# A change to a kernel

A Trainium2 kernel in raw Bass. Each change is traced through the code before it is run; then its result is given, and at the end why.

## The inputs

The reference program's inputs, by name, type and shape:

~~~text
x: float32 [8, 128, 512]
ctx_4096: float32 [8, 128, 512]
mask_BxSxS2_ff1: float32 [8, 128, 128]
g_xattn: float32 [2]
g_ffn: float32 [2]
L0_ffn_w_gate: float32 [1376, 512]
L0_ffn_w_up: float32 [1376, 512]
L0_ffn_w_down: float32 [512, 1376]
L1_xattn_wq: float32 [512, 4096]
L1_xattn_wk: float32 [512, 1024]
L1_xattn_wv: float32 [512, 1024]
L1_xattn_wo: float32 [4096, 512]
L1_ffn_W_base: float32 [512, 512]
L1_ffn_b_base: float32 [512]
L1_ffn_W_router: float32 [8, 512]
L1_ffn_b_router: float32 [8]
L1_ffn_lora_A: float32 [8, 512, 16]
L1_ffn_lora_B: float32 [8, 16, 512]
~~~

## The kernel

This version passes the check below. Parts that the changes do not touch are left out, as marked.

~~~python
from contextlib import ExitStack
import concourse.bass as bass
from concourse import mybir
from concourse.alu_op_type import AluOpType as ALU
ACT = mybir.ActivationFunctionType
F32 = mybir.dt.float32
F32R = mybir.dt.float32r
BF16 = mybir.dt.bfloat16
FP8 = mybir.dt.float8e4
I32 = mybir.dt.int32
AX_X = mybir.AxisListType.X
P = 128
B = 8
S = 128
T = B * S
D = 512
C = D // P
HQ, G, DH = 32, 8, 128
R = HQ // G
HALF = T // 2
INTER = 1376
IC = -(-INTER // P)
ILAST = INTER - (IC - 1) * P
BLK = 32
E, RANK = 8, 16
# ... lines 26 to 31 left out
def build(nc, x, ctx_in, mask, g_xattn, g_ffn, w_gate, w_up, w_down, wq, wk, wv, wo,
# ... lines 33 to 36 left out
    root = ExitStack()
    with root:
        def sem(name):
            return root.enter_context(nc.semaphore(name))
        def alloc(stack, name, shape, dt):
            return stack.enter_context(nc.sbuf_tensor(name, shape, dt))
        def bank(stack, name, shape, dt):
            return stack.enter_context(nc.psum_tensor(name, shape, dt))
        tab = alloc(root, "tab", [P, 3, P], F32)
        ident, cos_t, sin_t = tab[:, 0, :], tab[:, 1, :], tab[:, 2, :]
        ident16 = alloc(root, "ident16", [P, P], BF16)
        gates = alloc(root, "gates", [P, 4], F32)
        tg = alloc(root, "tg", [P, 4], F32)
        neg_half = alloc(root, "neg_half", [P, 1], F32)
        x_res = alloc(root, "x_res", [P, B, D], F32)
        mask_lim = alloc(root, "mask_lim", [P, B, S], F32)
        xT_hi = alloc(root, "xT_hi", [P, C, T], F32R)
# ... lines 54 to 59 stand in the diff
        rn = alloc(root, "rn", [P, 2, 2], F32)
        xn = alloc(root, "xn", [P, D], F32)
        kt_sb = raw0[:, 0:2 * T].rearrange("p (a t) -> p a t", a=2)
        v_sb = raw0[:, 2 * T:4 * T].rearrange("p (a b d) -> p a b d", a=2, b=B)
        wb_raw = raw1[:, 0:C * D].rearrange("p (c n) -> p c n", c=C)
        wq_raw = raw1[:, C * D:2 * C * D].rearrange("p (h c n) -> p h c n", h=R, c=C)
        s_kv = [sem("s_kv0"), sem("s_kv1")]
        s_wqraw = [sem(f"s_wqraw{h}") for h in range(R)]
        s_dw = sem("s_dw")
        def load_wq(sp, g, h):
            sp.dma_start(wq_raw[:, h, :, :],
                         wq[:, bass.ds((g * R + h) * DH, DH)].rearrange("(c p) n -> p c n", p=P)).then_inc(s_wqraw[h], 16)
        def load_kv_heads(sp, par, g):
# ... lines 73 to 78 stand in the diff
        s_tg, s_const = sem("s_tg"), sem("s_const")
        s_dve = sem("s_dve")
        s_var, s_root, s_rstd, s_applied = sem("s_var"), sem("s_root"), sem("s_rstd"), sem("s_applied")
        def product3(pe, out_ap, lhs, rhs, start=True, stop=True):
            pe.matmul(out_ap, lhs[0], rhs[0], start=start, stop=False)
            pe.matmul(out_ap, lhs[0], rhs[1], start=False, stop=False)
            return pe.matmul(out_ap, lhs[1], rhs[0], start=False, stop=stop)
        def need(eng, s, value):
            if not isinstance(value, int) or value > 0:
                eng.wait_ge(s, value)
# ... lines 89 to 99 left out
        def ln_stats(dve, src, slot=0):
# ... lines 101 to 115 left out
        def ln_apply(act, src, dst, slot=0):
            ln_n[2] += 1
            act.wait_ge(s_rstd, ln_n[2])
            act.activation(dst, src, ACT.Identity, bias=rn[:, slot, 1:2], scale=rn[:, slot, 0:1]).then_inc(s_applied, 1)
        with ExitStack() as mid:
            wguT = alloc(mid, "wguT", [P, 2, C, INTER], BF16)
            wdT = alloc(mid, "wdT", [P, IC, D], BF16)
# ... lines 123 to 142 stand in the diff
                NB = INTER // BLK
# ... lines 144 to 154 left out
                b_k = [bk, bc]
# ... lines 156 to 158 left out
                s_kmm, s_kswap, s_kt1, s_kt2, s_krot = (sem(n) for n in ("s_kmm", "s_kswap", "s_kt1", "s_kt2", "s_krot"))
                s_vmm, s_vev = sem("s_vmm"), sem("s_vev")
                s_kst, s_vst = sem("s_kst"), sem("s_vst")
                s_xT, s_xhi, s_xlo = (sem(n) for n in ("s_xT", "s_xhi", "s_xlo"))
                s_sim, s_max, s_exp, s_pn, s_av, s_res = (sem(n) for n in ("s_sim", "s_max", "s_exp", "s_pn", "s_av", "s_res"))
                s_wraw = [sem(f"s_wraw{i}") for i in range(3)]
                s_wsc, s_wu, s_wr, s_wq, s_wT, s_wTc = (sem(n) for n in ("s_wsc", "s_wu", "s_wr", "s_wq", "s_wT", "s_wTc"))
                blk = st.enter_context(nc.Block())
                NT = IC + C
# ... lines 168 to 177 stand in the diff
                    n = 2 * D if t < IC else INTER
                    return buf[0:tile_rows(t), 0:n].rearrange("p (n k) -> p n k", k=BLK)
                def blocks_of(t):
                    return (2 * D if t < IC else INTER) // BLK
# ... lines 182 to 184 left out
                def _(sp):
# ... lines 186 to 220 left out
                    for t in range(STEPS):
# ... lines 222 to 231 left out
                        if 0 <= u < UNITS:
                            sp.wait_ge(s_krot, u + 1)
                            g, half = 4 * (u // 8) + (u % 8) // 2, u % 2
# ... lines 235 to 240 left out
                def _(pool):
# ... lines 242 to 249 left out
                    for t in range(STEPS):
# ... lines 251 to 254 left out
                        u = t - KV0
# ... lines 256 to 262 stand in the diff
                            pool.tensor_tensor(k_rot[:, :], k_t1[:, :], k_t2[:, :], ALU.add).then_inc(s_krot, 1)
                        if t < NT:
                            pool.wait_ge(s_wr, t + 1)
                            need(pool, s_wT, t - 1)
                            pool.tensor_tensor(w_view(w_q[:, t % 2, :], t), w_view(w_u[:, t % 2, :], t),
                                               scale_view(w_s[:, t % 3, :], t), ALU.mult).then_inc(s_wq, 1)
# ... lines 269 to 331 left out
                def _(dve):
# ... lines 333 to 395 left out
                    for t in range(STEPS):
# ... lines 397 to 437 left out
                        if 0 <= t - 1 < B:
                            dve.wait_ge(s_xhi, t)
                            dve.tensor_tensor(xb_lo[:, :, :], by_chunk(bt[:, :]), xb_hi[:, :, :].bitcast(F32),
                                              ALU.subtract).then_inc(s_xlo, 1)
# ... lines 442 to 448 stand in the diff
                            dve.wait_ge(s_mask, 16 * B)
                            link(dve, dve.tensor_scalar(mask_lim[:, :, :], mask_lim[:, :, :], 0.0, None, ALU.not_equal))
                            dve.tensor_scalar(mask_lim[:, :, :], mask_lim[:, :, :], 0.5, 2.0 * BIG, ALU.subtract, ALU.mult)
# ... lines 452 to 517 left out
            with ExitStack() as st:
# ... lines 519 to 521 left out
                xn2 = alloc(st, "xn2", [P, D], F32)
# ... lines 523 to 531 left out
                i_q = alloc(st, "i_q", [P, INTER], BF16)
                i_qT = alloc(st, "i_qT", [P, 2, IC, P], BF16)
                gu = [[bank(st, f"b_gu{i}{j}", [P, 512], F32) for j in range(2)] for i in range(2)]
                bit = [bank(st, f"b_it{i}", [P, 1024], BF16) for i in range(2)]
                bxt = bit[1][:, 512:1024]
                bn2 = bank(st, "b_n2", [P, 512], F32)
                bd = bank(st, "b_d", [P, 512], F32)
                NTL = [(0, 512), (512, 512), (1024, INTER - 1024)]
                s_xsc, s_xw, s_x8, s_isc, s_iw, s_i8 = (
                    sem(n) for n in ("s_xsc", "s_xw", "s_x8", "s_isc", "s_iw", "s_i8"))
                s_xq, s_xqT, s_xqTc = sem("s_xq"), sem("s_xqT"), sem("s_xqTc")
                s_gu, s_sil, s_mul = sem("s_gu"), sem("s_sil"), sem("s_mul")
# ... lines 544 to 549 stand in the diff
                    return B + min(b + 5, B) + b + 1
                def to_blocks(ap):
                    return ap.rearrange("p (n k) -> p n k", k=BLK)
                def over_block(sc, j, n):
                    return sc[:, j, :].unsqueeze(2).broadcast_to([P, n // BLK, BLK])
# ... lines 555 to 561 left out
                def _(pool):
# ... lines 563 to 575 left out
                    def inner_back(b):
                        pool.wait_ge(s_i8, b + 1)
                        need(pool, s_iqT, b)
                        pool.tensor_tensor(to_blocks(i_q[:, :]), to_blocks(i_8[:, :]), over_block(is_, 1, INTER),
                                           ALU.mult).then_inc(s_iq, 1)
                    ln_root(pool, 0)
# ... lines 582 to 588 stand in the diff
                            input_units(s + 1)
                            input_back(s + 1)
                        if s + 2 < B:
# ... lines 592 to 598 stand in the diff
                    def exponent_scale(sc):
                        link(dve, dve.tensor_scalar(sc[:, 1, :].bitcast(I32), sc[:, 0, :].bitcast(I32), EXP_BITS, None,
                                                    ALU.bitwise_and))
                        link(dve, dve.tensor_scalar(sc[:, 1, :], sc[:, 1, :], TINY, 16.0, ALU.max, ALU.mult))
# ... lines 603 to 627 left out
                    ln_stats(dve, x_res[:, 1, :], 0)
# ... lines 629 to 634 stand in the diff
                            input_scale(input_max(s + 1))
# ... lines 636 to 650 left out
                        if 2 <= s < B + 2:
                            b = s - 2
                            dve.wait_ge(s_dn, b + 1)
                            dve.scalar_tensor_tensor(x_res[:, b, :], bd[:, :], tg[:, 2:3], x_res[:, b, :],
# ... lines 655 to 660 stand in the diff
                            toks = slice(b * P, (b + 1) * P)
                            dve.tensor_tensor(xT_lo[:, :, toks], by_chunk(bn2[:, :]), xT_hi[:, :, toks].bitcast(F32),
                                              ALU.subtract).then_inc(s_n2lo, 1)
                @blk.scalar
                def _(act):
# ... lines 666 to 668 left out
                    def x_from_psum(b):
                        act.wait_ge(s_xqT, b + 1)
                        need(act, s_gu, 3 * b)
                        act.activation(x_qT[:, :, :], by_chunk(bxt), ACT.Copy).then_inc(s_xqTc, 1)
                    def silu(s, i):
                        o, n = NTL[i]
                        q = 3 * s + i
# ... lines 676 to 681 stand in the diff
                    for s in range(B + 3):
                        if s < B:
                            silu(s, 0)
# ... lines 685 to 710 stand in the diff
                        pe.wait_ge(s_xq, b + 1)
# ... lines 712 to 717 stand in the diff
                            pe.wait_ge(s_xqTc, s + 1)
                            for i, (o, n) in enumerate(NTL):
                                q = 3 * s + i
                                need(pe, s_mul, q - 1)
                                for j in range(2):
                                    for c in range(C):
# ... lines 724 to 768 stand in the diff
            nmax = alloc(st, "nmax", [P, 2, R], F32)
            rsum = alloc(st, "rsum", [P, R], F32)
            rinv = alloc(st, "rinv", [P, R], F32)
            pT = alloc(st, "pT", [P, R, S], F32)
            oT_hi = alloc(st, "oT_hi", [P, 2, R, S], F32R)
            oT_lo = alloc(st, "oT_lo", [P, 2, R, S], F32R)
            b_s = [bank(st, f"c_s{i}", [P, 512], F32) for i in range(2)]
            b_q = [bank(st, f"c_q{i}", [P, 512], F32) for i in range(2)]
            b_pt = bank(st, "c_pt", [P, 512], F32)
# ... lines 778 to 792 stand in the diff
            ra_lo = alloc(st, "ra_lo", [P, C, NRT], F32R)
            lb = alloc(st, "lb", [P, D], F32)
            bias_b = alloc(st, "bias_b", [P, D], F32)
            bias_r = alloc(st, "bias_r", [P, E], F32)
# ... lines 797 to 805 left out
            s_dr, s_da, s_db, s_dbias = (sem(n) for n in ("s_dr", "s_da", "s_db", "s_dbias"))
            s_wbT, s_wbhi, s_wblo, s_rT, s_rTc, s_rahi, s_ralo = (
                sem(n) for n in ("s_wbT", "s_wbhi", "s_wblo", "s_rT", "s_rTc", "s_rahi", "s_ralo"))
# ... lines 809 to 811 left out
            s_out, s_kvec, s_gbias = sem("s_out"), sem("s_kvec"), sem("s_gbias")
# ... lines 813 to 823 left out
            def splits(k, j, last):
                b = j % 8
# ... lines 826 to 833 stand in the diff
                        step(k, j, False)
                for j in range(2, END):
                    step(NWIN - 1, j, True)
            J_NORM, J_TRANS, J_BASE = 10, 11, 12
# ... lines 838 to 842 left out
            def _(sp):
                def load_wo(slot, g, h):
                    sp.dma_start(wo_raw[:, slot, :], wo[bass.ds((g * R + h) * DH, DH), :]).then_inc(s_woraw[slot], 16)
                def query_weights(g, w0):
                    for h in range(R):
                        sp.wait_ge(s_wqlo, w0 - R + h + 1)
                        load_wq(sp, g, h)
                def output_weights(g, w0, h0):
                    for h in (h0, h0 + 1):
                        need(sp, s_wolo, w0 + h - 1)
# ... lines 853 to 860 stand in the diff
                                 lora_A[e].rearrange("(c p) r -> p c r", p=P)).then_inc(s_da, 16)
                sp.dma_start(lb[:, :], lora_B.rearrange("e r o -> (e r) o")).then_inc(s_db, 16)
                sp.dma_start(bias_b[:, :], b_base.rearrange("(a n) -> a n", a=1).broadcast_to([P, D])).then_inc(s_dbias, 16)
                sp.dma_start(bias_r[:, :], b_router.rearrange("(a n) -> a n", a=1).broadcast_to([P, E])).then_inc(s_dbias, 16)
# ... lines 865 to 879 left out
                    sp.dma_start(out[b], x_res[:, b, :]).then_inc(s_out, 16)
# ... lines 881 to 892 stand in the diff
                    pool.tensor_tensor(pn[:, :, :], pr[:, :, :], rinv[:, :].unsqueeze(2).broadcast_to([P, R, S]),
                                       ALU.mult).then_inc(s_nrm, 1)
                def step(k, j, last):
                    n = WIN * k + j
# ... lines 897 to 911 stand in the diff
                pool.memset(going[:, :, 1:E], 1.0).then_inc(s_kvec, 1)
                pool.wait_ge(s_dbias, 32)
                pool.tensor_tensor(bias_b[:, :], bias_b[:, :], tg[:, 3:4].broadcast_to([P, D]), ALU.mult).then_inc(s_gbias, 1)
                pool.wait_ge(s_gbias, 1)
# ... lines 916 to 932 stand in the diff
                    for h in range(R):
# ... lines 934 to 942 left out
                def step(k, j, last):
# ... lines 944 to 947 left out
                        ln_apply(act, x_res[:, b, :], xn[:, :])
# ... lines 949 to 955 stand in the diff
                        back(n - 1)
# ... lines 957 to 963 stand in the diff
                        act.activation(ra_hi[:, :, :], ra[:, :, :], ACT.Copy).then_inc(s_rahi, 1)
                    if b is not None:
                        act.wait_ge(s_n3T, b + 1)
# ... lines 967 to 1008 stand in the diff
                    dve.tensor_tensor(sc_m[:, :, :], by_chunk(b_s[par][:, :]),
                                      mask_lim[:, b, :].unsqueeze(1).broadcast_to([P, R, S]), ALU.min).then_inc(s_msk, 1)
# ... lines 1011 to 1022 left out
                def residual(m, par, b):
                    dve.wait_ge(s_o, m + 1)
                    dve.scalar_tensor_tensor(x_res[:, b, :], b_o[par][:, :], tg[:, 1:2], x_res[:, b, :],
                                             ALU.mult, ALU.add).then_inc(s_acc, 1)
                def step(k, j, last):
# ... lines 1028 to 1041 stand in the diff
                    if last and j == J_BASE:
                        dve.wait_ge(s_rahi, 1)
                        dve.tensor_tensor(ra_lo[:, :, :], ra[:, :, :], ra_hi[:, :, :].bitcast(F32),
                                          ALU.subtract).then_inc(s_ralo, 1)
# ... lines 1046 to 1052 stand in the diff
                        dve.wait_ge(s_acc, n - 2 + 3)
                        ln_stats(dve, x_res[:, j - J_NORM, :])
# ... lines 1055 to 1062 left out
                def input_lo(b):
                    dve.wait_ge(s_n3hi, b + 1)
                    toks = slice(b * P, (b + 1) * P)
# ... lines 1066 to 1076 left out
                def sparsemax(g):
# ... lines 1078 to 1104 left out
                    for i in range(2):
                        lg = b_lg[2 * g + i][:, 0:2 * NRT].rearrange("p (b n) -> p b n", b=2)
                        for b in range(2):
# ... lines 1108 to 1129 stand in the diff
            def _(pe):
                def scores(n, par, b, g2, q_ready, kv_ready):
                    pe.wait_ge(s_qrot, q_ready)
                    pe.wait_ge(s_kv[g2], kv_ready)
                    for h in range(R):
# ... lines 1135 to 1148 stand in the diff
                        last = pe.transpose(b_pt[:, h * S:(h + 1) * S], pn[:, h, :], ident)
# ... lines 1150 to 1162 left out
                def step(k, j, last):
# ... lines 1164 to 1172 left out
                    if bb is not None and j <= WIN:
# ... lines 1174 to 1180 stand in the diff
                        project(n - 2, j % 2, (j - 2) // 8 % 2, 8 * k + 4 * ((j - 2) // 8) + 4)
# ... lines 1182 to 1208 left out
                def logits(g):
                    pe.wait_ge(s_ralo, 1)
                    pe.wait_ge(s_olo, G * B)
                    for i in range(GRP):
                        b = GRP * g + i
                        pe.wait_ge(s_n3lo, b + 1)
                        toks = slice(b * P, (b + 1) * P)
# ... lines 1216 to 1225 left out
                def lora(b):
                    pe.wait_ge(s_hTc, b // GRP + 1)
                    pe.wait_ge(s_db, 16)
# ... lines 1229 to 1248 stand in the diff
                for b in range(GRP, B):
# ... lines 1250 to 1276 left out
~~~

## The check

Each version is built for the chip and then run in the instruction-level simulator with its race detector on. The run must end, and the outputs must be finite and agree with the reference within bounds. A version can fail by a data race, a semaphore race, a deadlock, NaN or inf, wrong values, a read of memory that it has not written, or a refusal by the build. The simulator fills memory that was never written with NaN and refuses most reads of bytes that still belong to an earlier tile. The race detector takes semaphore waits and drains, with what follows from them, as order. Queue order serves between TensorE's matmuls and transposes, except in the row-tile case below; on another engine it does not order a compute instruction's write after an earlier compute instruction's read, whatever the distance. It also counts as data races, when nothing orders them, two engines on one PSUM bank and 32-partition quadrant, reads included; two matmuls from different row tiles of one tiling mode into one bank and quadrant; and two Pool instructions in which different Q7 cores both read or both write the same 16 partitions, the cores being counted from each operand's start partition. A wait on an engine's compute instruction covers its earlier compute instructions. Most reads of SBUF or PSUM bytes last written under another tensor's name are refused, padding included.

## Change 1, to the kernel above

~~~diff
--- before.py
+++ after.py
@@ -54,6 +54,12 @@
         xT_lo = alloc(root, "xT_lo", [P, C, T], F32R)
         raw0 = alloc(root, "raw0", [P, B * D], F32)
         raw1 = alloc(root, "raw1", [P, 2 * C * 512], F32)
+        split0 = alloc(root, "split0", [P, 2, C * 512], F32R)
+        split1 = alloc(root, "split1", [P, 2, C * 512], F32R)
+        raw2 = alloc(root, "raw2", [P, 3, INTER], F32)
+        r_swap = alloc(root, "r_swap", [P, HALF], F32)
+        r_cos = alloc(root, "r_cos", [P, HALF], F32)
+        r_sin = alloc(root, "r_sin", [P, HALF], F32)
         stats = alloc(root, "stats", [P, 2, 6], F32)
         mv = alloc(root, "mv", [P, 2, 2], F32)
         ve = alloc(root, "ve", [P, 2, 2], F32)
@@ -73,6 +79,48 @@
             sp.dma_start(kt_sb[:, par, :], kt_dram[bass.ds(g, 1), :, :].rearrange("a p t -> p (a t)")).then_inc(s_kv[par], 16)
             sp.dma_start(v_sb[:, par, :, :], v_dram[:, :, bass.ds(g * DH, DH)].rearrange("b p d -> p b d"))\
               .then_inc(s_kv[par], 16)
+        wq_hi = split0[:, 0, :].rearrange("p (h c n) -> p h c n", h=R, c=C)
+        wq_lo = split0[:, 1, :].rearrange("p (h c n) -> p h c n", h=R, c=C)
+        qT = raw2[:, :, :].rearrange("p a n -> p (a n)")[:, 0:2 * R * HALF].rearrange(
+            "p (a h t) -> p a h t", a=2, h=R)
+        s_wqhi, s_wqlo = sem("s_wqhi"), sem("s_wqlo")
+        s_qmm, s_qswap, s_qt1, s_qt2, s_qrot = (sem(n) for n in ("s_qmm", "s_qswap", "s_qt1", "s_qt2", "s_qrot"))
+        def by_seq(ap):
+            return ap.rearrange("p (b s) -> p b s", s=S)
+        def over_seqs(tab_ap):
+            return tab_ap.unsqueeze(1).broadcast_to([P, B // 2, S])
+        def wq_split_hi(act, w, h):
+            act.wait_ge(s_wqraw[h], 4 * (w - h) + 16)
+            act.activation(wq_hi[:, h, :, :], wq_raw[:, h, :, :], ACT.Copy).then_inc(s_wqhi, 1)
+        def wq_split_lo(dve, w, h):
+            dve.wait_ge(s_wqhi, w + 1)
+            dve.tensor_tensor(wq_lo[:, h, :, :], wq_raw[:, h, :, :], wq_hi[:, h, :, :].bitcast(F32),
+                              ALU.subtract).then_inc(s_wqlo, 1)
+        def queries(pe, u, dst, half, h, w):
+            pe.wait_ge(s_wqlo, w)
+            need(pe, s_qt1, u - 1)
+            toks = slice(half * HALF, (half + 1) * HALF)
+            for c in range(C):
+                last = product3(pe, dst[:, :], (wq_hi[:, h, c, :], wq_lo[:, h, c, :]),
+                                (xT_hi[:, c, toks], xT_lo[:, c, toks]), c == 0, c == C - 1)
+            last.then_inc(s_qmm, 1)
+        def swap(act, u, src):
+            act.wait_ge(s_qmm, u + 1)
+            need(act, s_qt2, u)
+            act.activation(r_swap[0:64, :], src[64:128, :], ACT.Copy)
+            act.activation(r_swap[64:128, :], src[0:64, :], ACT.Copy).then_inc(s_qswap, 1)
+        def sin_part(pool, u):
+            pool.wait_ge(s_qswap, u + 1)
+            need(pool, s_qrot, u)
+            pool.tensor_tensor(by_seq(r_sin[:, :]), by_seq(r_swap[:, :]), over_seqs(sin_t), ALU.mult).then_inc(s_qt2, 1)
+        def cos_part(dve, u, src):
+            dve.wait_ge(s_qswap, u + 1)
+            need(dve, s_qrot, u)
+            dve.tensor_tensor(by_seq(r_cos[:, :]), by_seq(src[:, :]), over_seqs(cos_t), ALU.mult).then_inc(s_qt1, 1)
+        def rotate(dve, u, half, h):
+            dve.wait_ge(s_qt1, u + 1)
+            dve.wait_ge(s_qt2, u + 1)
+            dve.tensor_tensor(qT[:, half, h, :], r_cos[:, :], r_sin[:, :], ALU.add).then_inc(s_qrot, 1)
         s_tab, s_gates, s_mask = sem("s_tab"), sem("s_gates"), sem("s_mask")
         s_x = [sem(f"s_x{b}") for b in range(B)]
         s_ctx = [sem(f"s_ctx{b}") for b in range(B)]
@@ -123,20 +171,18 @@
             with ExitStack() as st:
                 ctx_sb = raw0[:, :].rearrange("p (b d) -> p b d", b=B)
                 kv_raw = raw1[:, :].rearrange("p (j c n) -> p j c n", j=2, c=C)
-                kv_hi = alloc(st, "kv_hi", [P, 2, C, 512], F32R)
-                kv_lo = alloc(st, "kv_lo", [P, 2, C, 512], F32R)
+                kv_hi = split0[:, :, :].rearrange("p j (c n) -> p j c n", c=C)
+                kv_lo = split1[:, :, :].rearrange("p j (c n) -> p j c n", c=C)
                 xb_hi = alloc(st, "xb_hi", [P, C, P], F32R)
                 xb_lo = alloc(st, "xb_lo", [P, C, P], F32R)
                 sim_p = alloc(st, "sim_p", [P, P], F32)
                 sim_n = alloc(st, "sim_n", [P, P], F32)
                 sm = alloc(st, "sm", [P, 4], F32)
-                k_swap = alloc(st, "k_swap", [P, HALF], F32)
-                k_t1 = alloc(st, "k_t1", [P, HALF], F32)
-                k_t2 = alloc(st, "k_t2", [P, HALF], F32)
+                k_swap, k_t1, k_t2 = r_swap, r_cos, r_sin
                 k_rot = alloc(st, "k_rot", [P, HALF], F32)
                 v_out = alloc(st, "v_out", [P, 512], F32)
                 WQ = INTER
-                w_raw = alloc(st, "w_raw", [P, 3, WQ], F32)
+                w_raw = raw2
                 w_u = alloc(st, "w_u", [P, 2, WQ], F32)
                 w_m = alloc(st, "w_m", [P, WQ], F32)
                 w_q = alloc(st, "w_q", [P, 2, WQ], BF16)
@@ -168,10 +214,6 @@
                 UNITS = 16
                 KV0 = 2
                 STEPS = UNITS + KV0
-                def by_batch(buf):
-                    return buf[:, :].rearrange("p (b s) -> p b s", s=S)
-                def over_batches(tab_ap):
-                    return tab_ap.unsqueeze(1).broadcast_to([P, B // 2, S])
                 def tile_rows(t):
                     return ILAST if t == IC - 1 else P
                 def w_view(buf, t, k=None):
@@ -256,7 +298,7 @@
                         if 0 <= u < UNITS:
                             pool.wait_ge(s_kswap, u + 1)
                             need(pool, s_krot, u)
-                            pool.tensor_tensor(by_batch(k_t2), by_batch(k_swap), over_batches(sin_t), ALU.mult).then_inc(s_kt2, 1)
+                            pool.tensor_tensor(by_seq(k_t2[:, :]), by_seq(k_swap[:, :]), over_seqs(sin_t), ALU.mult).then_inc(s_kt2, 1)
                             pool.wait_ge(s_kt2, u + 1)
                             pool.wait_ge(s_kt1, u + 1)
                             need(pool, s_kst, 16 * u)
@@ -442,7 +484,7 @@
                         if 0 <= u < UNITS:
                             dve.wait_ge(s_kswap, u + 1)
                             need(dve, s_krot, u)
-                            dve.tensor_tensor(by_batch(k_t1), by_batch(b_k[u % 2]), over_batches(cos_t), ALU.mult).then_inc(s_kt1, 1)
+                            dve.tensor_tensor(by_seq(k_t1[:, :]), by_seq(b_k[u % 2][:, :]), over_seqs(cos_t), ALU.mult).then_inc(s_kt1, 1)
                             if u == 7:
                                 split_kv_lo(1)
                         if t == 3:
@@ -544,6 +586,10 @@
                 s_iq, s_iqT, s_iqTc, s_dn, s_res1 = (sem(n) for n in ("s_iq", "s_iqT", "s_iqTc", "s_dn", "s_res1"))
                 s_n2T, s_n2hi, s_n2lo = (sem(n) for n in ("s_n2T", "s_n2hi", "s_n2lo"))
                 blk = st.enter_context(nc.Block())
+                b_u = [gu[0][0], gu[0][1], gu[1][0], gu[1][1]]
+                UNITS_AT = {B: (0, 1), B + 1: (2,), B + 2: (3,)}
+                def units_at(s):
+                    return UNITS_AT.get(s, ())
                 def input_norms(b):
                     return B + b + 1 + max(b - 4, 0)
                 def output_norms(b):
@@ -582,7 +628,9 @@
                     ln_root(pool, 0)
                     input_units(0)
                     input_back(0)
-                    for s in range(B + 2):
+                    for s in range(B + 3):
+                        for u in units_at(s)[0:1]:
+                            sin_part(pool, u)
                         if 1 <= s <= B:
                             inner_back(s - 1)
                         if s + 1 < B:
@@ -592,7 +640,9 @@
                             ln_root(pool, 0)
                         if s < B:
                             inner_units(s)
-                        if s >= 2:
+                        for u in units_at(s)[1:]:
+                            sin_part(pool, u)
+                        if 2 <= s < B + 2:
                             ln_root(pool, 1)
                 @blk.vector
                 def _(dve):
@@ -629,6 +679,8 @@
                     input_scale(input_max(0))
                     input_round(0)
                     for s in range(B + 3):
+                        for u in units_at(s)[0:1]:
+                            cos_part(dve, u, b_u[u])
                         if 1 <= s <= B:
                             inner_round(s - 1)
                         if s + 1 < B:
@@ -655,6 +707,12 @@
                                                      ALU.mult, ALU.add).then_inc(s_res1, 1)
                             dve.wait_ge(s_res1, b + 1)
                             ln_stats(dve, x_res[:, b, :], 1)
+                        if B - R <= s < B:
+                            wq_split_lo(dve, s - B + R, s - B + R)
+                        for i, u in enumerate(units_at(s)):
+                            if i:
+                                cos_part(dve, u, b_u[u])
+                            rotate(dve, u, 0, u)
                         if s >= 3:
                             b = s - 3
                             dve.wait_ge(s_n2hi, b + 1)
@@ -676,6 +734,14 @@
                         act.wait_ge(s_gu, q + 1)
                         need(act, s_mul, q - 1)
                         act.activation(sil[:, q % 2, 0:n], gu[q % 2][0][:, 0:n], ACT.Silu).then_inc(s_sil, 1)
+                    def inner_from_psum(b):
+                        act.wait_ge(s_iqT, b + 1)
+                        need(act, s_dn, b - 1)
+                        act.activation(i_qT[:, b % 2, 0:8, :], bit[0][:, :].rearrange("p (c s) -> p c s", c=8), ACT.Copy)
+                        act.activation(i_qT[:, b % 2, 8:10, :], bit[1][:, 0:256].rearrange("p (c s) -> p c s", c=2),
+                                       ACT.Copy)
+                        act.activation(i_qT[0:ILAST, b % 2, 10, :], bit[1][0:ILAST, 256:384],
+                                       ACT.Copy).then_inc(s_iqTc, 1)
                     input_norm(0)
                     input_norm(1)
                     x_from_psum(0)
@@ -685,26 +751,25 @@
                         if s >= 3:
                             need(act, s_n2T, s - 3)
                             ln_apply(act, x_res[:, s - 3, :], xn2[:, :], 1)
+                        for u in units_at(s):
+                            swap(act, u, b_u[u])
                         if s < B:
                             silu(s, 1)
                             silu(s, 2)
-                        if 1 <= s <= B:
-                            b = s - 1
-                            act.wait_ge(s_iqT, b + 1)
-                            need(act, s_dn, b - 1)
-                            act.activation(i_qT[:, b % 2, 0:8, :], bit[0][:, :].rearrange("p (c s) -> p c s", c=8), ACT.Copy)
-                            act.activation(i_qT[:, b % 2, 8:10, :], bit[1][:, 0:256].rearrange("p (c s) -> p c s", c=2),
-                                           ACT.Copy)
-                            act.activation(i_qT[0:ILAST, b % 2, 10, :], bit[1][0:ILAST, 256:384],
-                                           ACT.Copy).then_inc(s_iqTc, 1)
+                        if 1 <= s < B:
+                            inner_from_psum(s - 1)
                         if s + 2 < B:
                             input_norm(s + 2)
                         if s + 1 < B:
                             x_from_psum(s + 1)
+                        if B - R <= s < B:
+                            wq_split_hi(act, s - B + R, s - B + R)
                         if s >= 3:
                             b = s - 3
                             act.wait_ge(s_n2T, b + 1)
                             act.activation(xT_hi[:, :, b * P:(b + 1) * P], by_chunk(bn2[:, :]), ACT.Copy).then_inc(s_n2hi, 1)
+                        if s == B:
+                            inner_from_psum(B - 1)
                 @blk.tensor
                 def _(pe):
                     def transpose_x(b):
@@ -712,6 +777,27 @@
                         for c in range(C):
                             last = pe.transpose(bxt[:, c * P:(c + 1) * P], x_q[:, c * P:(c + 1) * P], ident16[:, :])
                         last.then_inc(s_xqT, 1)
+                    def transpose_inner(b):
+                        pe.wait_ge(s_iq, b + 1)
+                        need(pe, s_iqTc, b)
+                        for i in range(IC):
+                            n = ILAST if i == IC - 1 else P
+                            last = pe.transpose(bit[i // 8][0:n, (i % 8) * P:(i % 8 + 1) * P],
+                                                i_q[:, i * P:i * P + n], ident16[:, :])
+                        last.then_inc(s_iqT, 1)
+                    def down(b):
+                        pe.wait_ge(s_iqTc, b + 1)
+                        need(pe, s_res1, b)
+                        for i in range(IC):
+                            n = ILAST if i == IC - 1 else P
+                            last = pe.matmul(bd[:, :], i_qT[0:n, b % 2, i, :], wdT[0:n, i, :], start=(i == 0), stop=(i == IC - 1))
+                        last.then_inc(s_dn, 1)
+                    def transpose_output(b):
+                        pe.wait_ge(s_applied, output_norms(b))
+                        need(pe, s_n2lo, b)
+                        for c in range(C):
+                            last = pe.transpose(bn2[:, c * P:(c + 1) * P], xn2[:, c * P:(c + 1) * P], ident)
+                        last.then_inc(s_n2T, 1)
                     transpose_x(0)
                     for s in range(B + 3):
                         if s < B:
@@ -724,45 +810,27 @@
                                         last = pe.matmul(gu[q % 2][j][:, 0:n], x_qT[:, c, :], wguT[:, j, c, o:o + n],
                                                          start=(c == 0), stop=(c == C - 1))
                                 last.then_inc(s_gu, 1)
-                        if 1 <= s <= B:
-                            b = s - 1
-                            pe.wait_ge(s_iq, b + 1)
-                            need(pe, s_iqTc, b)
-                            for i in range(IC):
-                                n = ILAST if i == IC - 1 else P
-                                last = pe.transpose(bit[i // 8][0:n, (i % 8) * P:(i % 8 + 1) * P],
-                                                    i_q[:, i * P:i * P + n], ident16[:, :])
-                            last.then_inc(s_iqT, 1)
+                        for u in units_at(s):
+                            pe.wait_ge(s_mul, 3 * B)
+                            pe.wait_ge(s_n2lo, B // 2)
+                            queries(pe, u, b_u[u], 0, u, u + 1)
+                        if 1 <= s < B:
+                            transpose_inner(s - 1)
                         if 2 <= s < B + 2:
-                            b = s - 2
-                            pe.wait_ge(s_iqTc, b + 1)
-                            need(pe, s_res1, b)
-                            for i in range(IC):
-                                n = ILAST if i == IC - 1 else P
-                                last = pe.matmul(bd[:, :], i_qT[0:n, b % 2, i, :], wdT[0:n, i, :], start=(i == 0), stop=(i == IC - 1))
-                            last.then_inc(s_dn, 1)
+                            down(s - 2)
                         if s >= 3:
-                            b = s - 3
-                            pe.wait_ge(s_applied, output_norms(b))
-                            need(pe, s_n2lo, b)
-                            for c in range(C):
-                                last = pe.transpose(bn2[:, c * P:(c + 1) * P], xn2[:, c * P:(c + 1) * P], ident)
-                            last.then_inc(s_n2T, 1)
+                            transpose_output(s - 3)
+                        if s == B:
+                            transpose_inner(s - 1)
                         if s + 1 < B:
                             need(pe, s_iqTc, s)
                             transpose_x(s + 1)
         with ExitStack() as st:
             WIN = 16
             NWIN = G * B // WIN
-            wq_hi = alloc(st, "wq_hi", [P, R, C, DH], F32R)
-            wq_lo = alloc(st, "wq_lo", [P, R, C, DH], F32R)
             wo_raw = alloc(st, "wo_raw", [P, 2, D], F32)
             wo_hi = alloc(st, "wo_hi", [P, 2, R, D], F32R)
             wo_lo = alloc(st, "wo_lo", [P, 2, R, D], F32R)
-            qT = alloc(st, "qT", [P, 2, R, HALF], F32)
-            q_swap = alloc(st, "q_swap", [P, HALF], F32)
-            q_t1 = alloc(st, "q_t1", [P, HALF], F32)
-            q_t2 = alloc(st, "q_t2", [P, HALF], F32)
             sc_m = alloc(st, "sc_m", [P, R, S], F32)
             pr = alloc(st, "pr", [P, R, S], F32)
             pn = alloc(st, "pn", [P, R, S], F32)
@@ -778,15 +846,14 @@
             b_ot = bank(st, "c_ot", [P, 512], F32)
             b_o = [bank(st, f"c_o{i}", [P, 512], F32) for i in range(2)]
             s_woraw = [sem("s_woraw0"), sem("s_woraw1")]
-            s_wqhi, s_wqlo, s_wohi, s_wolo = (sem(n) for n in ("s_wqhi", "s_wqlo", "s_wohi", "s_wolo"))
-            s_qmm, s_qswap, s_qt1, s_qt2, s_qrot = (sem(n) for n in ("s_qmm", "s_qswap", "s_qt1", "s_qt2", "s_qrot"))
+            s_wohi, s_wolo = sem("s_wohi"), sem("s_wolo")
             s_sc, s_msk, s_mx0, s_mx, s_ex, s_ri, s_nrm = (sem(n) for n in ("s_sc", "s_msk", "s_mx0", "s_mx", "s_ex", "s_ri", "s_nrm"))
             s_pT, s_pTc, s_oT, s_ohi, s_olo, s_o, s_acc = (sem(n) for n in ("s_pT", "s_pTc", "s_oT", "s_ohi", "s_olo", "s_o", "s_acc"))
             ER = E * RANK
             NRT = E + ER
             GRP = B // 2
-            wb_hi = alloc(st, "wb_hi", [P, C, D], F32R)
-            wb_lo = alloc(st, "wb_lo", [P, C, D], F32R)
+            wb_hi = split1[:, 0, :].rearrange("p (c n) -> p c n", c=C)
+            wb_lo = split1[:, 1, :].rearrange("p (c n) -> p c n", c=C)
             wr_raw = alloc(st, "wr_raw", [E, D], F32)
             ra = alloc(st, "ra", [P, C, NRT], F32)
             ra_hi = alloc(st, "ra_hi", [P, C, NRT], F32R)
@@ -826,8 +893,10 @@
                 more = not (last and j >= 8)
                 return (8 * k + 4 * (j // 8 + 1), b - 1 if more and 1 <= b <= 4 else None,
                         b - 4 if more and b >= 4 else None, (j // 8 + 1) % 2)
-            def run_steps(eng, step):
+            def run_steps(eng, step, after_first=None):
                 step(0, 0, False)
+                if after_first:
+                    after_first()
                 step(0, 1, False)
                 with eng.Fori(0, NWIN - 1) as k:
                     for j in range(2, WIN + 2):
@@ -853,8 +922,8 @@
                         load_wo(h % 2, g, h)
                 sp.dma_start(wr_raw[:, :], W_router).then_inc(s_dr, 16)
                 output_weights(0, 0, 0)
+                output_weights(0, 0, 2)
                 query_weights(1, R)
-                output_weights(0, 0, 2)
                 output_weights(1, R, 0)
                 for e in range(E):
                     sp.dma_start(ra[:, :, E + e * RANK:E + (e + 1) * RANK],
@@ -881,12 +950,6 @@
                 sp.wait_ge(s_out, 16 * B)
             @blk.gpsimd
             def _(pool):
-                def sin_part(u):
-                    pool.wait_ge(s_qswap, u + 1)
-                    need(pool, s_qrot, u)
-                    pool.tensor_tensor(q_t2[:, :].rearrange("p (b s) -> p b s", s=S),
-                                       q_swap[:, :].rearrange("p (b s) -> p b s", s=S),
-                                       sin_t.unsqueeze(1).broadcast_to([P, B // 2, S]), ALU.mult).then_inc(s_qt2, 1)
                 def normalise(n):
                     pool.wait_ge(s_ri, n + 1)
                     need(pool, s_pT, n)
@@ -897,15 +960,13 @@
                     if with_scores(j, last):
                         normalise(n)
                     if with_unit(j, last):
-                        sin_part(n + 4)
+                        sin_part(pool, n + 4)
                     b = batch_at(j, last, J_TRANS)
                     if b is not None:
                         pool.wait_ge(s_applied, NORMS + b + 1)
                         pool.tensor_tensor(x_res[:, b, :], x_res[:, b, :], bias_b[:, :], ALU.add).then_inc(s_xb, 1)
                     if batch_at(j, last, J_NORM) is not None:
                         ln_root(pool)
-                for u in range(4):
-                    sin_part(u)
                 for e in range(E):
                     pool.memset(kvec[:, :, e], float(e + 1))
                 pool.memset(going[:, :, 0], 0.0)
@@ -916,17 +977,9 @@
                 run_steps(pool, step)
             @blk.scalar
             def _(act):
-                def wq_split(w, h):
-                    act.wait_ge(s_wqraw[h], 4 * (w - h) + 16)
-                    act.activation(wq_hi[:, h, :, :], wq_raw[:, h, :, :], ACT.Copy).then_inc(s_wqhi, 1)
                 def wo_split(w, h, par):
                     act.wait_ge(s_woraw[h % 2], 8 * w + 16 - 8 * (h % 2))
                     act.activation(wo_hi[:, par, h, :], wo_raw[:, h % 2, :], ACT.Copy).then_inc(s_wohi, 1)
-                def swap(u, par):
-                    act.wait_ge(s_qmm, u + 1)
-                    need(act, s_qt2, u)
-                    act.activation(q_swap[0:64, :], b_q[par][64:128, :], ACT.Copy)
-                    act.activation(q_swap[64:128, :], b_q[par][0:64, :], ACT.Copy).then_inc(s_qswap, 1)
                 def exps(n):
                     act.wait_ge(s_mx, n + 1)
                     need(act, s_nrm, n)
@@ -949,7 +1002,7 @@
                     w, wq_head, wo_head, par = splits(k, j, last)
                     if wq_head is not None:
                         act.wait_ge(s_qmm, 8 * (2 * k + j // 8) + 4 + wq_head + 1)
-                        wq_split(w + wq_head, wq_head)
+                        wq_split_hi(act, w + wq_head, wq_head)
                     if wo_head is not None:
                         wo_split(w + wo_head, wo_head, par)
                     if with_output(j, last):
@@ -957,7 +1010,7 @@
                     if with_scores(j, last):
                         exps(n)
                     if with_unit(j, last):
-                        swap(n + 4, j % 2)
+                        swap(act, n + 4, b_q[j % 2])
                     if last and j == J_BASE:
                         act.wait_ge(s_rTc, 1)
                         act.wait_ge(s_da, 16 * E)
@@ -967,42 +1020,25 @@
                         act.activation(xT_hi[:, :, b * P:(b + 1) * P], by_chunk(b_x[:, :]), ACT.Copy).then_inc(s_n3hi, 1)
                     if with_output(j, last):
                         out_hi(n - 1, (j - 1) % 2)
-                for h in range(R):
-                    wq_split(h, h)
-                for u in range(4):
-                    swap(u, u % 2)
-                for h in range(R):
-                    wo_split(h, h, 0)
-                act.wait_ge(s_rT, 1)
-                act.activation(ra[:, :, 0:E], b_ot[:, 0:C * E].rearrange("p (c e) -> p c e", c=C), ACT.Copy).then_inc(s_rTc, 1)
-                for c in range(C):
-                    act.wait_ge(s_wbT, c + 1)
-                    act.activation(wb_hi[:, c, :], b_o[c % 2][:, :], ACT.Copy).then_inc(s_wbhi, 1)
-                run_steps(act, step)
+                def split_weights():
+                    act.wait_ge(s_rT, 1)
+                    act.activation(ra[:, :, 0:E], b_ot[:, 0:C * E].rearrange("p (c e) -> p c e", c=C), ACT.Copy).then_inc(s_rTc, 1)
+                    for c in range(C):
+                        act.wait_ge(s_wbT, c + 1)
+                        act.activation(wb_hi[:, c, :], b_o[c % 2][:, :], ACT.Copy).then_inc(s_wbhi, 1)
+                    for h in range(R):
+                        wo_split(h, h, 0)
+                run_steps(act, step, split_weights)
                 for g in range(2):
                     act.wait_ge(s_hT, g + 1)
                     need(act, s_lora, GRP * g)
                     act.activation(hwT[:, :, :], by_chunk(b_hw[g][:, :]), ACT.Copy).then_inc(s_hTc, 1)
             @blk.vector
             def _(dve):
-                def wq_split(w, h):
-                    dve.wait_ge(s_wqhi, w + 1)
-                    dve.tensor_tensor(wq_lo[:, h, :, :], wq_raw[:, h, :, :], wq_hi[:, h, :, :].bitcast(F32),
-                                      ALU.subtract).then_inc(s_wqlo, 1)
                 def wo_split(w, h, par):
                     dve.wait_ge(s_wohi, w + 1)
                     dve.tensor_tensor(wo_lo[:, par, h, :], wo_raw[:, h % 2, :], wo_hi[:, par, h, :].bitcast(F32),
                                       ALU.subtract).then_inc(s_wolo, 1)
-                def cos_part(u, par):
-                    dve.wait_ge(s_qswap, u + 1)
-                    need(dve, s_qrot, u)
-                    dve.tensor_tensor(q_t1[:, :].rearrange("p (b s) -> p b s", s=S),
-                                      b_q[par][:, :].rearrange("p (b s) -> p b s", s=S),
-                                      cos_t.unsqueeze(1).broadcast_to([P, B // 2, S]), ALU.mult).then_inc(s_qt1, 1)
-                def rotate(u, half, h):
-                    dve.wait_ge(s_qt1, u + 1)
-                    dve.wait_ge(s_qt2, u + 1)
-                    dve.tensor_tensor(qT[:, half, h, :], q_t1[:, :], q_t2[:, :], ALU.add).then_inc(s_qrot, 1)
                 def mask_and_max(n, par, b):
                     dve.wait_ge(s_sc, n + 1)
                     need(dve, s_ex, n)
@@ -1028,14 +1064,14 @@
                     n = WIN * k + j
                     w, wq_head, wo_head, par = splits(k, j, last)
                     if wq_head is not None:
-                        wq_split(w + wq_head, wq_head)
+                        wq_split_lo(dve, w + wq_head, wq_head)
                     if wo_head is not None:
                         wo_split(w + wo_head, wo_head, par)
                     if with_scores(j, last):
                         mask_and_max(n, j % 2, j % 8)
                         recip(n)
                     if with_unit(j, last):
-                        cos_part(n + 4, j % 2)
+                        cos_part(dve, n + 4, b_q[j % 2])
                     b = batch_at(j, last, J_TRANS)
                     if b is not None and j < WIN + 1:
                         input_lo(b)
@@ -1046,7 +1082,7 @@
                     if with_output(j, last):
                         out_lo(n - 1, (j - 1) % 2)
                     if with_unit(j, last):
-                        rotate(n + 4, (j + 4) % 8 // 4, (j + 4) % 4)
+                        rotate(dve, n + 4, (j + 4) % 8 // 4, (j + 4) % 4)
                     if with_projection(j, last):
                         residual(n - 2, j % 2, (j - 2) % 8)
                     if batch_at(j, last, J_NORM) is not None:
@@ -1108,22 +1144,16 @@
                             dve.tensor_tensor(hw[:, 2 * i + b, :, :], lg[:, b, E:NRT].rearrange("p (e r) -> p e r", e=E),
                                               w[:, 2 * i + b, :].unsqueeze(2).broadcast_to([P, E, RANK]),
                                               ALU.mult).then_inc(s_hw, 1)
-                def last_weights():
+                def split_weights():
                     for c in range(C):
                         dve.wait_ge(s_wbhi, c + 1)
                         dve.tensor_tensor(wb_lo[:, c, :], b_o[c % 2][:, :], wb_hi[:, c, :].bitcast(F32),
                                           ALU.subtract).then_inc(s_wblo, 1)
                     dve.drain().then_inc(s_acc, 2)
+                    for h in range(R):
+                        wo_split(h, h, 0)
                     dve.wait_ge(s_kvec, 1)
-                for h in range(R):
-                    wq_split(h, h)
-                for u in range(4):
-                    cos_part(u, u % 2)
-                    rotate(u, 0, u)
-                for h in range(R):
-                    wo_split(h, h, 0)
-                last_weights()
-                run_steps(dve, step)
+                run_steps(dve, step, split_weights)
                 for b in range(B):
                     lora(b)
             @blk.tensor
@@ -1135,14 +1165,6 @@
                         last = pe.matmul(b_s[par][:, h * S:(h + 1) * S], qT[:, b // 4, h, (b % 4) * S:(b % 4 + 1) * S],
                                          kt_sb[:, g2, b * S:(b + 1) * S], start=True, stop=True)
                     last.then_inc(s_sc, 1)
-                def queries(u, par, half, h, w):
-                    pe.wait_ge(s_wqlo, w)
-                    need(pe, s_qt1, u - 1)
-                    toks = slice(half * HALF, (half + 1) * HALF)
-                    for c in range(C):
-                        last = product3(pe, b_q[par][:, :], (wq_hi[:, h, c, :], wq_lo[:, h, c, :]),
-                                        (xT_hi[:, c, toks], xT_lo[:, c, toks]), c == 0, c == C - 1)
-                    last.then_inc(s_qmm, 1)
                 def transposes(m):
                     pe.wait_ge(s_nrm, m + 1)
                     for h in range(R):
@@ -1174,7 +1196,7 @@
                         base(bb)
                     if with_unit(j, last):
                         i = j + 4
-                        queries(n + 4, j % 2, i % 8 // 4, i % 4, 8 * k + 4 * (i // 8) + i % 4 + 1)
+                        queries(pe, n + 4, b_q[j % 2], i % 8 // 4, i % 4, 8 * k + 4 * (i // 8) + i % 4 + 1)
                     if with_output(j, last):
                         weigh_v(n - 1, (j - 1) // 8 % 2, (j - 1) % 8)
                     if with_projection(j, last):
@@ -1229,20 +1251,19 @@
                     pe.wait_ge(s_acc, G * B + 2)
                     need(pe, s_yo, b - 1)
                     pe.matmul(b_o[b % 2][:, :], hwT[:, b % GRP, :], lb[:, :], start=True, stop=True).then_inc(s_lora, 1)
-                for u in range(4):
-                    queries(u, u % 2, 0, u, u + 1)
-                pe.wait_ge(s_dr, 16)
-                for c in range(C):
-                    last = pe.transpose(b_ot[:, c * E:(c + 1) * E], wr_raw[:, c * P:(c + 1) * P], ident[0:E, 0:E])
-                last.then_inc(s_rT, 1)
-                pe.wait_ge(s_dw, 16)
-                for c in range(C):
-                    need(pe, s_wblo, c - 1)
-                    for o in range(C):
-                        last = pe.transpose(b_o[c % 2][:, o * P:(o + 1) * P], wb_raw[:, o, c * P:(c + 1) * P], ident)
-                    last.then_inc(s_wbT, 1)
-                pe.wait_ge(s_rTc, 1)
-                run_steps(pe, step)
+                def transpose_weights():
+                    pe.wait_ge(s_dr, 16)
+                    for c in range(C):
+                        last = pe.transpose(b_ot[:, c * E:(c + 1) * E], wr_raw[:, c * P:(c + 1) * P], ident[0:E, 0:E])
+                    last.then_inc(s_rT, 1)
+                    pe.wait_ge(s_dw, 16)
+                    for c in range(C):
+                        need(pe, s_wblo, c - 1)
+                        for o in range(C):
+                            last = pe.transpose(b_o[c % 2][:, o * P:(o + 1) * P], wb_raw[:, o, c * P:(c + 1) * P], ident)
+                        last.then_inc(s_wbT, 1)
+                    pe.wait_ge(s_rTc, 1)
+                run_steps(pe, step, transpose_weights)
                 for b in range(GRP):
                     lora(b)
                 transpose_weighted(1)
~~~

### Trace

1. Hunks in order.
- Root: adds `split0`, `split1`, `raw2`, `r_swap`, `r_cos`, `r_sin`. Moves the query-weight splits, `qT` and the rotation helpers with semaphores `s_wqhi` to `s_qrot` to the root.
- First block: `kv_hi`, `kv_lo`, `w_raw`, `k_swap`, `k_t1`, `k_t2` become views, and `by_batch` becomes `by_seq`.
- Second block: query units 0 to 3 run at s = 8, 9, 10 in the `gu` banks. The wq splits run at s = 4..7, and PE and ACT are reordered at s = B.
- Third block: `wq_hi`, `wq_lo`, `qT`, `q_*` and `wb_*` move to the root buffers. Units 0..3 leave the prologue.
- `run_steps` gains `after_first`. The weight work of ACT, DVE and PE (wo splits, wb splits, transposes) now runs after `step(0, 0)`.
- SP: `output_weights(0, 0, 2)` moves before `query_weights(1, R)`.

2. Shapes. `split0` is [P, 2, 2048], viewed as [P, 2, 4, 512] for kv and as [P, 4, 4, 128] for wq. `raw2` flat has 4128 elements, and `qT` takes 2·4·512 = 4096. `wb_hi` is 2048 elements of `split1`. All fit. Reads and writes go under one tensor name per byte, so the renamed-tensor refusal does not arise from these views.

3. Space. The third block sheds wq 16384, qT 16384, q_* 6144 and wb 16384, which is 55296 bytes. The root gains 16384·2 + 16512 + 6144 = 55424, so the third block grows by 128 bytes. Printed root buffers plus printed third-block buffers come to about 211 KB of about 212,800 bytes, and some allocations are left out, so no total can be formed. The first block's sum is unchanged. The second block's full list is also left out.

4. Do the query matmuls in the `gu` banks collide with silu and mul? PE waits `s_mul` ≥ 24, the last mul, which itself consumed the silu output. `s_n2lo` ≥ 4 covers batches 0..3 of `xT_lo`, and DVE waited `s_n2hi` before each, so tokens 0..511 are ready. Four units use four banks. ACT reads a bank in `swap`, and DVE reads it only after `s_qswap`. These accesses are ordered.

5. Weight splits, s = 4..7: w = h = 0..3. ACT waits `s_wqraw[h]` ≥ 16 and DVE waits `s_wqhi` ≥ w+1. The loads for g = 0 are in left-out lines. The next load, `query_weights(1, R)`, waits `s_wqlo` ≥ h+1, so overwriting is guarded.

6. Step s = 8 of the second block. Pool: `sin_part(0)`, `inner_back(7)`, `sin_part(1)`, `ln_root(pool, 1)`. DVE: `cos_part(0)`, `inner_round(7)`, residual of b = 6, `ln_stats(..., 1)`, `rotate(0)`, `cos_part(1)`. `sin_part(1)` needs `s_qrot` ≥ 1, from `rotate(0)`. If `ln_stats` waited for `s_root`, DVE would sit before `rotate(0)` while Pool sat before `ln_root`, a cycle. The body of `ln_stats` is left out, so this stays open and carries no weight alone.

7. Third block, the moved prologue. What does SP need before the bias loads? In order:
- `wr_raw`.
- `output_weights(0, 0, 0)`: `need(sp, s_wolo, w0 + h - 1)` gives -1 and 0, so no waits.
- `output_weights(0, 0, 2)`: h = 2 waits `s_wolo` ≥ 1, and h = 3 waits ≥ 2.
- `query_weights(1, R)`: `s_wqlo` ≥ 1..4, already met.
- `output_weights(1, R, 0)`: `s_wolo` ≥ 3 and ≥ 4.
- Only then the `ra` loads, `lb`, and the `bias_b` and `bias_r` DMAs that carry `s_dbias` to 32.

8. Who increments `s_wolo`? Only DVE's `wo_split`. Its first four calls were in the DVE prologue, before `run_steps`. Now they stand in `split_weights`, passed as `after_first`, so they follow all of DVE's `step(0, 0)`.

9. Does DVE's `step(0, 0)` finish without Pool? It contains `rotate(dve, n + 4, ...)` under `with_unit(j, last)`. That predicate is not printed. Units 0..3 are computed beforehand, PE calls `queries(n + 4, ...)` with i = j + 4, and `rotate` targets half (j+4)%8//4 and head (j+4)%4. Unit 4 (half 1, head 0) therefore has no place but n = 0, and the counted waits on `s_qmm` for unit 5 and later depend on it. So j = 0 runs unit 4, and `rotate` waits `s_qt1` ≥ 5 and `s_qt2` ≥ 5.

10. Who gives the fifth `s_qt2`? `sin_part(pool, n + 4)` in Pool's `step(0, 0)`, inside `run_steps(pool, step)`. Ahead of that call, in Pool's body, stand the `kvec` and `going` memsets and then `pool.wait_ge(s_dbias, 32)`. The old removed `for u in range(4): sin_part(u)` was the only rotation work before it. Pool cannot pass until both bias DMAs land.

11. The cycle closes:
- Pool waits `s_dbias` ≥ 32 and needs SP to issue the bias loads.
- SP waits `s_wolo` ≥ 1 at h = 2 and needs DVE's first `wo_split`.
- DVE waits `s_qt2` ≥ 5 in `rotate(4)` and needs Pool's `sin_part(4)`.

Could another engine break it? ACT can do `exps(0)` and `swap(4)`: `s_qt2` ≥ 4 is met by the second block. It then enters `split_weights` and waits for `s_wbT`. PE passes `scores(0)` and `queries(4)`, then in `transpose_weights` needs `s_wblo` ≥ 1 at c = 2, which also comes from the stalled DVE. Neither increments `s_dbias`, `s_wolo` or `s_qt2`. In the old order DVE finished its wo splits before `step(0, 0)`, which let SP reach the bias loads first.

12. Does SP's new order matter? With `query_weights` first the same `s_wolo` ≥ 1 wait would still precede the bias loads, so the reorder neither causes nor cures the cycle.

13. Remaining: `dve.drain().then_inc(s_acc, 2)` now follows step 0, but residuals start at j = 2, so the `s_acc` counts stay aligned. PE's transposes into `b_o` and `b_ot` come before outputs at j ≥ 1. No race shows there.

14. Weighing. The cycle of step 11 does not depend on timing: three in-order queues each hold the increment the next needs. The one in step 6 would be the same kind of failure, met earlier, but rests on unseen lines. Space is unproven, with 128 bytes of growth. The forecast is a deadlock at the third block's first step.

Verdict before the run: it deadlocks (chance of passing: 4 in 100).

### Result

The version deadlocked.

~~~text
DeadlockException: Deadlock detected!
simulate(): machine quiescent with 33 timeline(s) still parked — deadlock:
  core 0 I-3633: parked on SemWait { wait: SyncWait { sync_type: semaphore, id: 197, ant_name: Some("s_wolo"), wait_mode: sem_ge_imm, wait_value: Some(1), wait_reg: None }, receive_overhead_ns: 0 }
  core 0 I-3879: parked on SemWait { wait: SyncWait { sync_type: semaphore, id: 215, ant_name: Some("s_dbias"), wait_mode: sem_ge_imm, wait_value: Some(32), wait_reg: None }, receive_overhead_ns: 35 }
  core 0 I-4185: parked on SemWait { wait: SyncWait { sync_type: semaphore, id: 216, ant_name: Some("s_wbT"), wait_mode: sem_ge_imm, wait_value: Some(3), wait_reg: None }, receive_overhead_ns: 8 }
  core 0 I-4883: parked on SemWait { wait: SyncWait { sync_type: semaphore, id: 112, ant_name: Some("s_qt2"), wait_mode: sem_ge_imm, wait_value: Some(5), wait_reg: None }, receive_overhead_ns: 7 }
[cut]
~~~

## Trying a fix

Step 11 found this: the cut message shows `s_wolo` ≥ 1 (SP), `s_dbias` ≥ 32 (Pool) and `s_qt2` ≥ 5 (DVE), with ACT on `s_wbT` ≥ 3 behind them. SP must issue both bias loads before any `s_wolo` wait; `after_first` then stays as written.

~~~diff
--- before.py
+++ after.py
@@ -922,4 +922,6 @@
                         load_wo(h % 2, g, h)
                 sp.dma_start(wr_raw[:, :], W_router).then_inc(s_dr, 16)
+                sp.dma_start(bias_b[:, :], b_base.rearrange("(a n) -> a n", a=1).broadcast_to([P, D])).then_inc(s_dbias, 16)
+                sp.dma_start(bias_r[:, :], b_router.rearrange("(a n) -> a n", a=1).broadcast_to([P, E])).then_inc(s_dbias, 16)
                 output_weights(0, 0, 0)
                 output_weights(0, 0, 2)
@@ -930,6 +932,4 @@
                                  lora_A[e].rearrange("(c p) r -> p c r", p=P)).then_inc(s_da, 16)
                 sp.dma_start(lb[:, :], lora_B.rearrange("e r o -> (e r) o")).then_inc(s_db, 16)
-                sp.dma_start(bias_b[:, :], b_base.rearrange("(a n) -> a n", a=1).broadcast_to([P, D])).then_inc(s_dbias, 16)
-                sp.dma_start(bias_r[:, :], b_router.rearrange("(a n) -> a n", a=1).broadcast_to([P, E])).then_inc(s_dbias, 16)
                 def window(k, last):
                     for j in range(1 if last else 2):
~~~

The bias loads need no DVE result, so `s_dbias` reaches 32, Pool enters `step(0, 0)`, and `sin_part(4)` brings `s_qt2` to 5. DVE then reaches the wb and wo splits and frees SP. Counts and space are unchanged, and both destinations belong to the third block alone. The risk is a fault behind the deadlock, in the steady loop or in left-out lines, such as a race on the shared root buffers. Chance of passing: 86 in 100.

The patched version passed the check.

The pass confirms that the cycle is gone; the patched version was not run on a chip. The patch cures the fault: it adds no wait and keeps every part of the change, but puts two loads ahead of the first `wo` loads. "SP must issue both bias loads before any `s_wolo` wait" is too strong: Pool's bias wait and multiply could instead move behind its first step, before `bias_b` is first added at `J_TRANS`.

## Why change 1 failed

The deciding rule comes from the code: in-order queues deadlock when each holds, behind its own wait, what the next one needs. Before the change, DVE ran its first `wo_split` calls ahead of `run_steps`. They needed only Pool's `sin_part(0)` to `sin_part(3)`, through the rotations ahead of them, and these stood before Pool's `s_dbias` wait, so SP could reach the bias loads. The Trainium skill's page "Debugging Trainium Hangs" lists unsatisfiable waits as a cause of hangs, so a chip would hang too (not run).

The trace in hindsight. The forecast was right. Steps 7 to 11 decided it, and they hold. Step 9 inferred the unprinted `with_unit`; the parked wait for the fifth `s_qt2` agrees. Step 6 left a second possible cycle open on the unseen body of `ln_stats`. That is settled, since the run got past the second block and the patched version keeps the same order there. Step 3's open space question is settled by the build; its 55296, 55424 and 128 recount correctly. Step 13 leaned on the unprinted `with_output`; the patched version passed with those lines unchanged.

To carry over. When a prologue's work moves behind an engine's first loop step, list every engine that waited on it and check that nothing this first step needs stands behind such a wait, here through SP's later loads and Pool's `s_dbias` wait.
